# A change to a kernel

A Trainium2 kernel in Tile for eight cores. Each change is traced through the code before it is run; then its result is given, and at the end why.

## The inputs

From the reference program:

~~~python
kernel_name = 'mk_decoder_preln_d1_seqx_r8_2ffd64'
~~~

The reference program's inputs, by name, type and shape, before any split over the cores:

~~~text
x: bfloat16 [8, 256, 128]
ctx_1024: bfloat16 [8, 512, 128]
L0_attn_Wq: bfloat16 [128, 128]
L0_attn_Wk: bfloat16 [128, 128]
L0_attn_Wv: bfloat16 [128, 128]
L0_attn_bias_table: bfloat16 [255, 16]
L0_attn_ln_gamma: bfloat16 [128]
L0_attn_ln_beta: bfloat16 [128]
L0_xattn_ln_m_g: bfloat16 [128]
L0_xattn_ln_m_b: bfloat16 [128]
L0_xattn_ln_l_g: bfloat16 [128]
L0_xattn_ln_l_b: bfloat16 [128]
L0_xattn_Wq: bfloat16 [128, 1024]
L0_xattn_Wkv: bfloat16 [128, 2048]
L0_xattn_Wout: bfloat16 [1024, 128]
L0_ffn_Wg: bfloat16 [8, 128]
L0_ffn_W1: bfloat16 [8, 128, 512]
L0_ffn_W2: bfloat16 [8, 256, 128]
~~~

## The kernel

This version passes the check below.

~~~python
import concourse.bass as bass
from concourse import mybir
F32 = mybir.dt.float32
F16 = mybir.dt.float16
BF16 = mybir.dt.bfloat16
U32 = mybir.dt.uint32
ALU = mybir.AluOpType
ACT = mybir.ActivationFunctionType
AX = mybir.AxisListType
EPS = 1e-5
CAP = 640
QS = 0.125 ** 0.5
def input_shard_spec():
    return {
        "x": (("core_a", "core_b", "hbm"), None, None),
        "ctx_1024": (("core_a", "core_b", "hbm"), None, None),
    }
def kernel(tc, ins, outs):
    nc = tc.nc
    x_d, c_d, out = ins["x"], ins["ctx_1024"], outs[0]
    from contextlib import ExitStack
    with ExitStack() as es:
        sb = es.enter_context(tc.sbuf_pool(name="sb", bufs=1))
        wk = es.enter_context(tc.sbuf_pool(name="wk", bufs=2))
        hp = es.enter_context(tc.sbuf_pool(name="hp", bufs=8))
        dr = es.enter_context(tc.tile_pool(name="dr", bufs=1, space=bass.MemoryType.DRAM))
        pss = es.enter_context(tc.psum_pool(name="pss", bufs=2))
        psv = es.enter_context(tc.psum_pool(name="psv", bufs=3))
        psa = es.enter_context(tc.psum_pool(name="psa", bufs=1))
        def sc_tile():
            return pss.tile([128, 1024], F32, name="sc")
        def ms_tile(shape, dt=F32):
            return psv.tile(shape, dt, name="pv")
        def pv_tile(shape, dt=F32):
            return psv.tile(shape, dt, name="pv")
        order = es.enter_context(ExitStack())
        order.enter_context(tc.manual_schedule())
        bt = ins["L0_attn_bias_table"]
        ext = dr.tile([255, 16], BF16, name="ext")
        nc.scalar.dma_start(out=ext[0:127, :], in_=bt[128:255, :])
        nc.scalar.dma_start(out=ext[127:255, :], in_=bt[254:255, :].to_broadcast([128, 16]))
        nc.scalar.preload_act_table_set("natural_log_exp_and_others")
        pid = nc.vector.partition_id()
        warm = sb.tile([128, 256], BF16, name="warm")
        idf = sb.tile([128, 128], F32, name="idf")
        hm = sb.tile([128, 16], F32, name="hm")
        ones_b = sb.tile([128, 128], BF16, name="ones_b")
        tri = sb.tile([128, 128], BF16, name="tri")
        ramp = sb.tile([128, 16], F32, name="ramp")
        iot = sb.tile([128, 8], F32, name="iot")
        idh = sb.tile([128, 128], F16, name="idh")
        idb = sb.tile([128, 128], BF16, name="idb")
        mhalf = sb.tile([128, 1], F32, name="mhalf")
        va = sb.tile([128, 2, 16, 9], F16, name="va")
        v2 = sb.tile([128, 6, 16, 65], F16, name="v2")
        q2 = sb.tile([128, 2, 8, 128], F16, name="q2")
        epst = sb.tile([128, 2], F32, name="epst")
        rows = {}
        nc.vector.memset(warm[:], 0.0)
        nc.gpsimd.memset(hm[:], 1.0)
        nc.gpsimd.affine_select(out=hm[:], in_=hm[:], compare_op=ALU.is_ge, fill=0.0, base=0,
                                pattern=[[-8, 16]], channel_multiplier=1)
        nc.gpsimd.affine_select(out=hm[:], in_=hm[:], compare_op=ALU.is_ge, fill=0.0, base=7,
                                pattern=[[8, 16]], channel_multiplier=-1)
        nc.gpsimd.memset(idf[:], 1.0)
        nc.gpsimd.affine_select(out=idf[:], in_=idf[:], compare_op=ALU.is_equal, fill=0.0, base=0,
                                pattern=[[-1, 128]], channel_multiplier=1)
        nc.gpsimd.memset(va[:, :, :, 8:9], 1.0)
        nc.gpsimd.memset(v2[:, :, :, 64:65], 1.0)
        nc.gpsimd.memset(mhalf[:], -0.5)
        nc.gpsimd.memset(ones_b[:], 1.0)
        nc.vector.memset(epst[:, 0:1], EPS)
        x = sb.tile([128, 2, 128], BF16, name="x")
        nc.sync.dma_start(out=x[:], in_=x_d.rearrange("o (n p) d -> p (o n) d", p=128))
        w1 = sb.tile([128, 3, 128], BF16, name="w1")
        for k, nm in enumerate(("Wq", "Wk", "Wv")):
            nc.sync.dma_start(out=w1[:, k, :], in_=ins["L0_attn_" + nm][:, :])
        c = sb.tile([128, 4, 128], BF16, name="c")
        nc.sync.dma_start(out=c[:], in_=c_d.rearrange("o (p n) d -> p (o n) d", p=128))
        tb1 = sb.tile([128, 128, 16], BF16, name="tb1")
        tb0 = sb.tile([128, 128, 16], BF16, name="tb0")
        a1 = bt[:, :]
        nc.sync.dma_start(out=tb1[:], in_=bass.AP(a1.tensor, a1.offset, [[16, 128], [16, 128], [1, 16]]))
        aff = sb.tile([4, 128], BF16, name="aff")
        for k, nm in enumerate(("m_g", "m_b", "l_g", "l_b")):
            nc.sync.dma_start(out=aff[k:k + 1, :], in_=ins["L0_xattn_ln_" + nm].rearrange("(o d) -> o d", o=1))
        a0 = ext[:, :]
        nc.sync.dma_start(out=tb0[:], in_=bass.AP(a0.tensor, a0.offset, [[16, 128], [16, 128], [1, 16]]))
        cbc = sb.tile([128, 16], BF16, name="cbc")
        nc.sync.dma_start(out=cbc[:], in_=bt[254:255, :].to_broadcast([128, 16]))
        for nm in ("L0_attn_ln_gamma", "L0_attn_ln_beta"):
            rows[nm] = sb.tile([128, 128], BF16, name="bc" + nm)
            nc.sync.dma_start(out=rows[nm][:],
                              in_=ins[nm].rearrange("(o d) -> o d", o=1).to_broadcast([128, 128]))
        wkv = sb.tile([128, 2048], BF16, name="wkv")
        nc.sync.dma_start(out=wkv[:], in_=ins["L0_xattn_Wkv"][:, :])
        wq2 = sb.tile([128, 1024], BF16, name="wq2")
        nc.sync.dma_start(out=wq2[:], in_=ins["L0_xattn_Wq"][:, :])
        wg = sb.tile([8, 128], BF16, name="wg")
        nc.sync.dma_start(out=wg[:], in_=ins["L0_ffn_Wg"][:, :])
        wout = sb.tile([128, 8, 128], BF16, name="wout")
        nc.sync.dma_start(out=wout[:], in_=ins["L0_xattn_Wout"].rearrange("(c p) d -> p c d", p=128))
        fw1 = sb.tile([128, 8, 512], BF16, name="fw1")
        nc.sync.dma_start(out=fw1[:], in_=ins["L0_ffn_W1"].rearrange("e d f -> d e f"))
        fw2 = sb.tile([128, 8, 2, 128], BF16, name="fw2")
        nc.sync.dma_start(out=fw2[:], in_=ins["L0_ffn_W2"].rearrange("e (c p) d -> p e c d", p=128))
        gam, bet = rows["L0_attn_ln_gamma"], rows["L0_attn_ln_beta"]
        def ln_stats(srcs, tag):
            n = len(srcs)
            st = wk.tile([128, n, 6], F32, name="st" + tag)
            mv = wk.tile([128, n, 2], F32, name="mv" + tag)
            for t in range(n):
                nc.vector.bn_stats(st[:, t, :], srcs[t])
            for t in range(n):
                nc.vector.bn_aggr(mv[:, t, :], st[:, t, :])
            lv = wk.tile([128, n], F32, name="lv" + tag)
            rs = wk.tile([128, n], F32, name="rs" + tag)
            nc.scalar.activation(lv[:], mv[:, :, 1], ACT.Ln, bias=epst[:, 0:1])
            nc.scalar.activation(rs[:], lv[:], ACT.Exp, scale=-0.5)
            return mv, rs
        def ln_stats_pow(src, tag, second=False):
            st = wk.tile([128, 6], F32, name="st" + tag)
            mv = wk.tile([128, 1, 2], F32, name="mv" + tag)
            nc.vector.bn_stats(st[:], src)
            nc.vector.bn_aggr(mv[:, 0, :], st[:])
            ve = wk.tile([128, 1], F32, name="ve" + tag)
            if second:
                nc.vector.tensor_scalar(ve[:], mv[:, 0, 1:2], 1.0 + EPS, EPS * EPS, ALU.mult, ALU.add)
            else:
                nc.vector.tensor_scalar(ve[:], mv[:, 0, 1:2], EPS, None, ALU.add)
            rs = wk.tile([128, 1], F32, name="rs" + tag)
            nc.gpsimd.tensor_tensor(rs[:], ve[:], mhalf[:], op=ALU.pow)
            return mv, rs
        def ln_apply(eng, dst, src, mv, rs, t):
            eng.tensor_scalar(dst, src, mv[:, t, 0:1], rs[:, t:t + 1], ALU.subtract, ALU.mult)
        wp = pv_tile([128, 256])
        def warm_into(p, n):
            for _ in range(n):
                nc.tensor.matmul(p[:, 0:256], warm[:, 0:128], warm[:], start=True, stop=True)
        def warm_ms(n):
            warm_into(ms_tile([128, 256]), n)
        def warm_up(n):
            for _ in range(n):
                nc.tensor.matmul(wp[:], warm[:, 0:128], warm[:], start=True, stop=True)
        warm_up(13)
        m4 = sb.tile([128, 4], F32, name="m4")
        mask = sb.tile([128, 4, 128], F16, name="mask")
        nc.vector.tensor_reduce(m4[:], hm[:].rearrange("p (g j) -> p j g", j=4), axis=AX.X, op=ALU.add)
        nc.vector.tensor_copy(mask[:], m4[:].unsqueeze(2).to_broadcast([128, 4, 128]))
        idb_p = ms_tile([128, 3, 128], BF16)
        mv, rs = ln_stats([x[:, 0, :], x[:, 1, :]], "x")
        nc.vector.tensor_copy(idb[:], idf[:])
        h = sb.tile([128, 2, 128], F32, name="h")
        for t in range(2):
            ln_apply(nc.vector, h[:, t, :], x[:, t, :], mv, rs, t)
        for k in range(3):
            nc.tensor.transpose(idb_p[:, k, :], w1[:, k, :], idb[:])
        wT = sb.tile([128, 3, 128], BF16, name="wT")
        nc.scalar.copy(wT[:], idb_p[:])
        hT_p = pv_tile([128, 2, 128])
        for t in range(2):
            nc.tensor.transpose(hT_p[:, t, :], h[:, t, :], idf[:])
        warm_up(2)
        stc = sb.tile([128, 4, 6], F32, name="stc")
        mvc = sb.tile([128, 4, 2], F32, name="mvc")
        lvc = sb.tile([128, 4], F32, name="lvc")
        rsc = sb.tile([128, 4], F32, name="rsc")
        nc.vector.bn_stats(stc[:, 0, :], c[:, 0, :])
        hTh = sb.tile([128, 256], F16, name="hTh")
        hTr = sb.tile([128, 2, 128], F16, name="hTr")
        hTl = sb.tile([128, 2, 128], F16, name="hTl")
        nc.vector.tensor_copy(hTh[:], hT_p[:].rearrange("p a b -> p (a b)"))
        qk_p = ms_tile([128, 2, 256])
        for k in range(2):
            nc.tensor.matmul(qk_p[:, k, :], wT[:, k, :], hTh[:], start=True, stop=True)
        warm_up(4)
        nc.vector.bn_stats(stc[:, 1, :], c[:, 1, :])
        q1 = sb.tile([128, 2, 128], F16, name="q1")
        k1 = sb.tile([128, 256], F16, name="k1")
        nc.vector.tensor_copy(q1[:].rearrange("p a b -> p (a b)"), qk_p[:, 0, :])
        nc.scalar.copy(k1[:], qk_p[:, 1, :])
        nc.scalar.copy(hTr[:], hT_p[:, :, ::-1])
        qbd = sb.tile([128, 2, 4, 128], F16, name="qbd")
        pt1 = {}
        def s1_mask(it):
            nc.vector.tensor_tensor(qbd[:, it], q1[:, it, :].unsqueeze(1).to_broadcast([128, 4, 128]), mask[:], op=ALU.mult)
        def s1_scores(it, gp, jt):
            s = sc_tile()
            for k in range(2):
                rows_ = slice(64 * gp + 32 * k, 64 * gp + 32 * k + 32)
                nc.tensor.matmul(s[:, k * 512:(k + 1) * 512], k1[rows_, jt * 128:(jt + 1) * 128],
                                 qbd[rows_, it].rearrange("p a b -> p (a b)"), start=True, stop=True)
            pt = sb.tile([128, 8, 128], F16, name="pt1_%d%d%d" % (it, gp, jt))
            nc.scalar.activation(pt[:].rearrange("p a c -> p (a c)"), s[:], ACT.Exp, scale=128 ** -0.5)
            pt1[it, gp, jt] = pt
        vr = sb.tile([128, 2, 2, 16, 8], F16, name="vr")
        def values():
            p = ms_tile([128, 2, 128])
            for t in range(2):
                nc.tensor.matmul(p[:, t, :], hTh[:, t * 128:(t + 1) * 128], wT[:, 2, :], start=True, stop=True)
            p2_ = pv_tile([128, 2, 128])
            for t in range(2):
                nc.tensor.matmul(p2_[:, t, :], hTr[:, t, :], wT[:, 2, :], start=True, stop=False)
                nc.tensor.matmul(p2_[:, t, :], hTl[:, t, :], wT[:, 2, :], start=False, stop=True)
            vp = p2_[:].rearrange("p t (h c) -> p t h c", c=8)
            nc.vector.tensor_copy(vr[:, :, 0], vp)
            for t in range(2):
                nc.vector.bn_aggr(mvc[:, t, :], stc[:, t, :])
            nc.vector.tensor_tensor(vr[:, :, 1], vp, vr[:, :, 0], op=ALU.subtract)
            for t in range(2, 4):
                nc.vector.bn_aggr(mvc[:, t, :], stc[:, t, :])
            nc.vector.tensor_copy(va[:, :, :, 0:8], p[:].rearrange("p t (h c) -> p t h c", c=8))
        cz = sb.tile([128, 4, 128], F32, name="cz")
        kvT = sb.tile([128, 768], F16, name="kvT")
        affT = sb.tile([128, 4], F32, name="affT")
        mg, mb, lg, lb = [affT[:, k:k + 1] for k in range(4)]
        def ctx_norm():
            nc.scalar.activation(lvc[:], mvc[:, :, 1], ACT.Ln, bias=epst[:, 0:1])
            nc.scalar.activation(rsc[:], lvc[:], ACT.Exp, scale=-0.5)
            for t in range(4):
                ln_apply(nc.gpsimd if t == 3 else nc.vector, cz[:, t, :], c[:, t, :], mvc, rsc, t)
        def ctx_transpose():
            af_p = pv_tile([128, 4], BF16)
            nc.tensor.transpose(af_p[:], aff[:], idb[0:4, 0:4])
            nc.vector.tensor_copy(affT[:], af_p[:])
        def ctx_transpose_b():
            cT_p = ms_tile([128, 4, 128])
            for t in range(4):
                nc.tensor.transpose(cT_p[:, t, :], cz[:, t, :], idf[:])
            nc.scalar.activation(kvT[:, 0:512], cT_p[:].rearrange("p a b -> p (a b)"), ACT.Identity, bias=mb, scale=mg)
        xb = sb.tile([128, 2, 128], F32, name="xb")
        accb = {}
        def warm_acc(n):
            if not accb:
                accb[0] = psa.tile([128, 2, 2, 16, 8], F32, name="acc")
            for _ in range(n):
                nc.tensor.matmul(accb[0][:, 0].rearrange("p a b c -> p (a b c)"), warm[:, 0:128], warm[:],
                                 start=True, stop=True, skip_group_check=True)
        def bias_head(hd):
            b_p = accb[0]
            nc.tensor.matmul(b_p[:, :, :, hd, :], tb0[:, :, hd], vr[:, :, :, hd, :],
                             start=(hd == 0), stop=False, skip_group_check=True)
            nc.tensor.matmul(b_p[:, 0, :, hd, :], tb1[:, :, hd], vr[:, 1, :, hd, :],
                             start=False, stop=(hd == 15), skip_group_check=True)
        bias = sb.tile([128, 2, 16, 8], F32, name="bias")
        far = sb.tile([128, 16, 8], F32, name="far")
        def bias_far():
            p = pv_tile([128, 16, 8])
            for hl in range(2):
                nc.tensor.matmul(p[:], ones_b[:], vr[:, 0, hl], start=(hl == 0), stop=(hl == 1))
            nc.vector.tensor_tensor(far[:], p[:], cbc[:].unsqueeze(2).to_broadcast([128, 16, 8]), op=ALU.mult)
        def bias_far_add():
            nc.vector.tensor_tensor(bias[:, 1], bias[:, 1], far[:], op=ALU.add)
        def bias_evac():
            b_p = accb[0]
            nc.vector.tensor_copy(bias[:], b_p[:, :, 0])
            nc.vector.tensor_tensor(bias[:], bias[:], b_p[:, :, 1], op=ALU.add)
        rec = sb.tile([128, 2, 2, 16], F32, name="rec")
        x1 = sb.tile([128, 2, 128], F32, name="x1")
        latl = sb.tile([128, 256], F16, name="latl")
        kT = sb.tile([128, 8, 768], F16, name="kT")
        st8 = {}
        def s1_pv(it):
            op = st8["op", it] = pv_tile([128, 16, 9])
            for hd in range(16):
                for jt in range(2):
                    nc.tensor.matmul(op[:, hd, :], pt1[it, hd // 8, jt][:, hd % 8, :], va[:, jt, hd, :],
                                     start=(jt == 0), stop=(jt == 1))
        def s1_norm_a(it):
            op = st8["op", it]
            nc.vector.reciprocal(rec[:, 0, it, :], op[:, :, 8])
            o1 = st8["o1", it] = wk.tile([128, 128], F32, name="o1")
            o1v = o1[:].rearrange("p (h c) -> p h c", c=8)
            nc.vector.tensor_tensor(o1v, op[:, :, 0:8], rec[:, 0, it, :].unsqueeze(2).to_broadcast([128, 16, 8]),
                                    op=ALU.mult)
            nc.vector.tensor_tensor(o1v, o1v, bias[:, it], op=ALU.add)
            mv, rs = st8["mv", it] = ln_stats_pow(o1[:], "o")
            nc.vector.scalar_tensor_tensor(o1[:], o1[:], mv[:, 0, 0:1], gam[:], ALU.subtract, ALU.mult)
        def s1_norm_b(it):
            mv, rs = st8["mv", it]
            nc.vector.scalar_tensor_tensor(x1[:, it, :], st8["o1", it][:], rs[:, 0:1], xb[:, it, :], ALU.mult, ALU.add)
            st8["ml", it] = ln_stats_pow(x1[:, it, :], "l", second=True)
        def latent_z(it):
            mv, rs = st8["ml", it]
            z = st8["z", it] = wk.tile([128, 128], F32, name="z")
            ln_apply(nc.vector, z[:], x1[:, it, :], mv, rs, 0)
        def latent_a(it):
            z = st8["z", it]
            zT_p = ms_tile([128, 128])
            nc.tensor.transpose(zT_p[:], z[:], idf[:])
            cols = slice(it * 128, (it + 1) * 128)
            hi = kvT[:, 512 + it * 128:512 + (it + 1) * 128]
            latf = wk.tile([128, 128], F32, name="latf")
            nc.vector.tensor_scalar(latf[:], zT_p[:], lg, lb, ALU.mult, ALU.add)
            nc.vector.tensor_copy(hi, latf[:])
            nc.vector.tensor_tensor(latl[:, cols], latf[:], hi, op=ALU.subtract)
        def q2_mm(it, half):
            cols = slice(it * 128, (it + 1) * 128)
            hi = kvT[:, 512 + it * 128:512 + (it + 1) * 128]
            p = st8["q", it, half] = pv_tile([128, 4, 128])
            for k in range(4):
                pr = half * 4 + k
                nc.tensor.matmul(p[:, k, :], wq2[:, pr * 128:(pr + 1) * 128], hi, start=(k == 0), stop=False,
                                 skip_group_check=True)
            for k in range(4):
                pr = half * 4 + k
                nc.tensor.matmul(p[:, k, :], wq2[:, pr * 128:(pr + 1) * 128], latl[:, cols], start=False, stop=(k == 3),
                                 skip_group_check=True)
        def q2_ev(it, half, eng=0):
            p = st8["q", it, half]
            dst = q2[:, it, half * 4:half * 4 + 4, :]
            if eng:
                nc.scalar.activation(dst, p[:], ACT.Copy, scale=QS)
            else:
                nc.vector.tensor_scalar(dst, p[:], QS, None, ALU.mult)
        def s1_finish(it):
            s1_pv(it)
            s1_norm_a(it)
            s1_norm_b(it)
        def latent(it):
            latent_z(it)
            latent_a(it)
            for half in range(2):
                q2_mm(it, half)
                q2_ev(it, half)
        def k_ctx(pr, eng):
            p = pv_tile([128, 512])
            nc.tensor.matmul(p[:], wkv[:, pr * 128:(pr + 1) * 128], kvT[:, 0:512], start=True, stop=True)
            (nc.scalar.copy if eng else nc.vector.tensor_copy)(kT[:, pr, 0:512], p[:])
        def kc_unit(j, dummies=0):
            p = sc_tile()
            warm_into(p, dummies)
            for k in range(2):
                pr = 2 * j + k
                nc.tensor.matmul(p[:, k * 512:(k + 1) * 512], wkv[:, pr * 128:(pr + 1) * 128], kvT[:, 0:512],
                                 start=True, stop=True)
            nc.scalar.copy(kT[:, 2 * j:2 * j + 2, 0:512], p[:].rearrange("p (a b) -> p a b", a=2))
        def v_unit(jt):
            p = sc_tile()
            for hf in range(2):
                nc.tensor.matmul(p[:, hf * 512:(hf + 1) * 512], kvT[:, jt * 128:(jt + 1) * 128],
                                 wkv[:, 1024 + hf * 512:1024 + (hf + 1) * 512], start=True, stop=True)
            nc.scalar.copy(v2[:, jt, :, 0:64], p[:].rearrange("p (h c) -> p h c", c=64))
        def k_lat_half(it, half, eng=0):
            lo = 512 + it * 128
            p = pv_tile([128, 4, 128])
            for k in range(4):
                pr = half * 4 + k
                nc.tensor.matmul(p[:, k, :], wkv[:, pr * 128:(pr + 1) * 128], kvT[:, lo:lo + 128],
                                 start=True, stop=True)
            (nc.scalar.copy if eng else nc.vector.tensor_copy)(kT[:, half * 4:half * 4 + 4, lo:lo + 128], p[:])
        def k_lat(it):
            for half in range(2):
                k_lat_half(it, half)
        def v_proj(jt, hf, eng=0):
            p = pv_tile([128, 512])
            nc.tensor.matmul(p[:], kvT[:, jt * 128:(jt + 1) * 128],
                             wkv[:, 1024 + hf * 512:1024 + (hf + 1) * 512], start=True, stop=True)
            (nc.scalar.copy if eng else nc.vector.tensor_copy)(v2[:, jt, hf * 8:(hf + 1) * 8, 0:64],
                                                               p[:].rearrange("p (h c) -> p h c", c=64))
        ptA, ptB = {}, {}
        def s2_ctx(it, pr):
            s = sc_tile()
            for jt in range(4):
                for r in range(2):
                    rows_ = slice(64 * r, 64 * r + 64)
                    nc.tensor.matmul(s[:, r * 512 + jt * 128:r * 512 + (jt + 1) * 128],
                                     kT[rows_, pr, jt * 128:(jt + 1) * 128], q2[rows_, it, pr, :], start=True, stop=True)
            pt = sb.tile([128, 2, 4, 128], F16, name="ptA%d_%d" % (it, pr))
            nc.scalar.activation(pt[:].rearrange("p a b c -> p (a b c)"), s[:], ACT.Exp, scale=0.125 / QS)
            ptA[it, pr] = pt
        def s2_lat(it, pp):
            s = sc_tile()
            for k in range(2):
                pr = pp * 2 + k
                for j2 in range(2):
                    for r in range(2):
                        rows_ = slice(64 * r, 64 * r + 64)
                        o = r * 512 + k * 256 + j2 * 128
                        nc.tensor.matmul(s[:, o:o + 128], kT[rows_, pr, 512 + j2 * 128:512 + (j2 + 1) * 128],
                                         q2[rows_, it, pr, :], start=True, stop=True)
            pt = sb.tile([128, 2, 2, 2, 128], F16, name="ptB%d_%d" % (it, pp))
            nc.scalar.activation(pt[:].rearrange("p a b c d -> p (a b c d)"), s[:], ACT.Exp, scale=0.125 / QS)
            ptB[it, pp] = pt
        def p2(it, pr, r, jt):
            return ptA[it, pr][:, r, jt, :] if jt < 4 else ptB[it, pr // 2][:, r, pr % 2, jt - 4, :]
        x2 = sb.tile([128, 2, 128], F32, name="x2")
        accs = {}
        pooled = set()
        def pv_part(it, pp, ks, tag=""):
            n = len(ks)
            op = pv_tile([128, 2 * n, 65])
            for i, k in enumerate(ks):
                pr = 2 * pp + k
                for r in range(2):
                    for jt in range(6):
                        nc.tensor.matmul(op[:, 2 * i + r, :], p2(it, pr, r, jt), v2[:, jt, 2 * pr + r, :],
                                         start=(jt == 0), stop=(jt == 5))
            lo = 4 * pp + 2 * ks[0]
            rc = rec[:, 1, it, lo:lo + 2 * n]
            nc.vector.reciprocal(rc, op[:, :, 64])
            o = wk.tile([128, 2 * n, 64], F32, name="o2" + tag)
            nc.vector.tensor_tensor(o[:], op[:, :, 0:64], rc.unsqueeze(2).to_broadcast([128, 2 * n, 64]), op=ALU.mult)
            st8["o", it, pp, ks[0]] = o
        def ms_warm(n):
            p = ms_tile([128, 512])
            warm_into(p, n)
            return p
        def tr_part(it, pp, ks, tag="", dummies=0):
            n = len(ks)
            o = st8["o", it, pp, ks[0]]
            oT_p = ms_warm(dummies)[:, 0:n * 128].rearrange("p (a b) -> p a b", b=128)
            for i in range(n):
                nc.tensor.transpose(oT_p[:, i, :], o[:, 2 * i:2 * i + 2, :].rearrange("p r c -> p (r c)"), idf[:])
            oT = wk.tile([128, 2, n, 128], F16, name="oT" + tag)
            nc.vector.tensor_copy(oT[:, 0], oT_p)
            nc.vector.tensor_tensor(oT[:, 1], oT_p, oT[:, 0], op=ALU.subtract)
            for i, k in enumerate(ks):
                st8["oT", it, pp, k] = oT, i
        def out_pv(it, pp, pool=True):
            pv_part(it, pp, [0, 1])
            if not pool:
                return
            ov = st8["o", it, pp, 0][:].rearrange("p (k r) c -> p k (r c)", r=2)
            pooled.add((it, pp))
            oh = st8["oh", it, pp] = wk.tile([128, 2, 2, 128], F16, name="o2h")
            nc.gpsimd.tensor_copy(oh[:, 0], ov)
            nc.gpsimd.tensor_tensor(oh[:, 1], ov, oh[:, 0], op=ALU.subtract)
        def out_tr(it, pp, dummies=0):
            if (it, pp) not in pooled:
                return tr_part(it, pp, [0, 1], "", dummies)
            oh = st8["oh", it, pp]
            oT_p = ms_tile([128, 2, 2, 128], F16)
            for hl in range(2):
                for k in range(2):
                    nc.tensor.transpose(oT_p[:, hl, k, :], oh[:, hl, k, :], idh[:])
            oT = wk.tile([128, 2, 2, 128], F16, name="oT")
            nc.vector.tensor_copy(oT[:], oT_p[:])
            for k in range(2):
                st8["oT", it, pp, k] = oT, k
        def out_w(it, pp, ks=(0, 1)):
            first = not accs
            if first:
                accs[0] = psa.tile([128, 2, 128], F32, name="acc")
            for k in ks:
                oT, i = st8["oT", it, pp, k]
                for hl in range(2):
                    nc.tensor.matmul(accs[0][:, it, :], oT[:, hl, i, :], wout[:, 2 * pp + k, :],
                                     start=(first and k == 0 and hl == 0), stop=(pp == 3 and k == 1 and hl == 1),
                                     skip_group_check=True)
            if pp == 3 and ks[-1] == 1:
                nc.vector.tensor_tensor(x2[:, it, :], accs[0][:, it, :], x1[:, it, :], op=ALU.add)
                if it == 1:
                    accs.clear()
        def s2_out(it, pp):
            out_pv(it, pp)
            out_tr(it, pp)
            out_w(it, pp)
        wgT = sb.tile([128, 8], F32, name="wgT")
        tTh = sb.tile([128, 256], F16, name="tTh")
        mx = sb.tile([128, 2, 8], F32, name="mx")
        oh = sb.tile([128, 2, 2, 8], BF16, name="oh")
        gw = sb.tile([128, 2, 2, 8], F32, name="gw")
        w = sb.tile([128, 2, 8], F32, name="w")
        df = sb.tile([128, 2, 1], F32, name="df")
        def router(it, dummies=0):
            xT_p = ms_warm(dummies)[:, 0:128]
            nc.tensor.transpose(xT_p, x2[:, it, :], idf[:])
            st = wk.tile([128, 6], F32, name="stt")
            nc.vector.bn_stats(st[:], x2[:, it, :])
            xTf = wk.tile([128, 128], F32, name="xTf")
            nc.vector.tensor_copy(xTf[:], xT_p)
            st8["xT", it] = xTf, st
        def router_s(it):
            xTf, st = st8["xT", it]
            mv = wk.tile([128, 1, 2], F32, name="mvt")
            nc.vector.bn_aggr(mv[:, 0, :], st[:])
            ve = wk.tile([128, 1], F32, name="vet")
            nc.vector.tensor_scalar(ve[:], mv[:, 0, 1:2], EPS, None, ALU.add)
            rs = wk.tile([128, 1], F32, name="rst")
            nc.gpsimd.tensor_tensor(rs[:], ve[:], mhalf[:], op=ALU.pow)
            st8["rt", it] = mv, rs
        def router_2(it, dummies=0):
            xTf, st = st8["xT", it]
            lg_p = ms_warm(dummies)[:, 0:8]
            nc.tensor.matmul(lg_p, xTf[:], wgT[:], start=True, stop=True)
            ix = wk.tile([128, 8], U32, name="ix")
            nc.vector.max_with_indices(mx[:, it, :], ix[:], lg_p)
            nc.vector.tensor_tensor(oh[:, it], iot[:].unsqueeze(1).to_broadcast([128, 2, 8]),
                                    ix[:, 0:2].unsqueeze(2).to_broadcast([128, 2, 8]), op=ALU.is_equal)
        def router_z(it):
            mv, rs = st8["rt", it]
            tz = st8["tz"] = wk.tile([128, 128], F32, name="tz")
            ln_apply(nc.vector, tz[:], x2[:, it, :], mv, rs, 0)
        def router_t(it, dummies=0):
            p = pv_tile([128, 512])
            warm_into(p, dummies)
            nc.tensor.transpose(p[:, 0:128], st8["tz"][:], idf[:])
            nc.vector.tensor_copy(tTh[:, it * 128:(it + 1) * 128], p[:, 0:128])
        def router_b(it):
            router_z(it)
            router_t(it)
        def gates_a(it):
            nc.vector.tensor_scalar(df[:, it], mx[:, it, 0:1], mx[:, it, 1:2], 0.5, ALU.subtract, ALU.mult)
        def gates_b(it):
            mv, rs = st8["rt", it]
            th = wk.tile([128, 1], F32, name="th")
            nc.scalar.activation(th[:], df[:, it], ACT.Tanh, scale=rs[:, 0:1])
            gt = wk.tile([128, 2, 1], F32, name="gt")
            nc.gpsimd.tensor_scalar(gt[:, 0], th[:], 0.5, 0.5, ALU.mult, ALU.add)
            nc.gpsimd.tensor_scalar(gt[:, 1], th[:], -0.5, 0.5, ALU.mult, ALU.add)
            nc.gpsimd.tensor_tensor(gw[:, it], oh[:, it], gt[:].to_broadcast([128, 2, 8]), op=ALU.mult)
            nc.gpsimd.tensor_tensor(w[:, it], gw[:, it, 0], gw[:, it, 1], op=ALU.add)
        def gates(it):
            gates_a(it)
            gates_b(it)
        wm = sb.tile([128, 2, 8], F32, name="wm")
        rmask = sb.tile([128, 8], F32, name="rmask")
        good = sb.tile([128, 64], F32, name="good")
        gmin = sb.tile([128, 1], BF16, name="gmin")
        def flags():
            rv = rec[:].rearrange("p a b c -> p (a b c)")
            lo_ok = wk.tile([128, 64], F32, name="lo_ok")
            nc.vector.tensor_scalar(lo_ok[:], rv, 1.0 / 6e4, None, ALU.is_ge)
            nc.vector.scalar_tensor_tensor(good[:], rv, 1.0, lo_ok[:], ALU.is_le, ALU.mult)
        def flags_b():
            nc.vector.tensor_reduce(gmin[:], good[:], axis=AX.X, op=ALU.min)
        cnts = [sb.tile([128, 10], F32, name="cnt%d" % k) for k in range(2)]
        calls = [sb.tile([128, 8, 10], F32, name="call%d" % k) for k in range(2)]
        yb = sb.tile([128, 2, 128], BF16, name="yb")
        every = [sb.tile([128, 8, 128], BF16, name="every%d" % t) for t in range(2)]
        group = [list(range(8))]
        block, free = ExitStack(), []
        def send(cc, sem, dst, src):
            cc.remote_dma_broadcast_einops(dst[:], src, remote_sem=sem, repeat="R p f -> S p R f")
        def open_block():
            cc = block.enter_context(tc.collective(replica_groups=group, sems=3,
                                                   shared_outs=[calls[0][:], every[0][:], every[1][:]]))
            free.extend([cc, list(cc.sems)])
        def exchange(dst, src):
            if free:
                cc, sems = free
                sem = sems.pop(0)
                send(cc, sem, dst, src[:])
                cc.wait_inc(sem, 16, acquire=[dst[:]])
            else:
                with tc.collective(replica_groups=group, shared_outs=[dst[:]], sems=1) as cc:
                    send(cc, cc.sems[0], dst, src[:])
                    cc.wait_inc(cc.sems[0], 16, acquire=[dst[:]])
            return dst
        def outputs():
            if not free:
                open_block()
                free[1].pop(0)
            cc, sems = free
            for t in range(2):
                combine(t)
                send(cc, sems[t], every[t], yb[:, t, :])
            for t in range(2):
                cc.wait_inc(sems[t], 16, acquire=[every[t][:]])
                for half in range(2):
                    (nc.scalar if half and t else nc.sync).dma_start(
                        out=out[half * 4:half * 4 + 4, t * 128:(t + 1) * 128, :].rearrange("r p d -> p r d"),
                        in_=every[t][:, half * 4:half * 4 + 4, :])
            block.close()
            free.clear()
        def counts(flagged, dummies=0):
            cnt_p = ms_warm(dummies)
            for t in range(2):
                for k in range(2):
                    nc.tensor.matmul(cnt_p[:, 0:8], ones_b[:], oh[:, t, k, :], start=(t == 0 and k == 0),
                                     stop=(t == 1 and k == 1))
            nc.tensor.matmul(cnt_p[:, 8:9], ones_b[:], gmin[:], start=True, stop=True)
            cnt = cnts[flagged]
            nc.vector.tensor_copy(cnt[:, 0:9], cnt_p[:, 0:9])
            return exchange(calls[flagged], cnt)
        def positions():
            pos_p = ms_tile([128, 2, 8])
            for k in range(2):
                nc.tensor.matmul(pos_p[:, 0, :], tri[:], oh[:, 0, k, :], start=(k == 0), stop=(k == 1))
            for k in range(2):
                nc.tensor.matmul(pos_p[:, 1, :], tri[:], oh[:, 1, k, :], start=(k == 0), stop=False)
                nc.tensor.matmul(pos_p[:, 1, :], ones_b[:], oh[:, 0, k, :], start=False, stop=(k == 1))
            pos = sb.tile([128, 2, 8], F32, name="pos")
            nc.vector.tensor_copy(pos[:], pos_p[:])
            return pos
        def weights(call, pos):
            ctmp = sb.tile([128, 8, 8], F32, name="ctmp")
            nc.vector.tensor_tensor(ctmp[:], call[:, :, 0:8].rearrange("p r e -> p e r"),
                                    rmask[:].unsqueeze(1).to_broadcast([128, 8, 8]), op=ALU.mult)
            base = sb.tile([128, 8], F32, name="base")
            nc.vector.tensor_reduce(base[:], ctmp[:], axis=AX.X, op=ALU.add)
            nc.vector.tensor_tensor(pos[:], pos[:], base[:].unsqueeze(1).to_broadcast([128, 2, 8]), op=ALU.add)
            nc.vector.scalar_tensor_tensor(wm[:], pos[:], float(CAP) - 0.5, w[:], ALU.is_lt, ALU.mult)
        ye = sb.tile([128, 2, 8, 128], F16, name="ye")
        yr = sb.tile([128, 8, 128], F16, name="yr")
        def up(t, e2):
            h_p = sc_tile()
            for k in range(2):
                for f in range(4):
                    o = (f // 2) * 512 + k * 256 + (f % 2) * 128
                    nc.tensor.matmul(h_p[:, o:o + 128], fw1[:, 2 * e2 + k, f * 128:(f + 1) * 128],
                                     tTh[:, t * 128:(t + 1) * 128], start=True, stop=True)
            ge = wk.tile([128, 512], F16, name="ge")
            nc.scalar.activation(ge[:], h_p[:, 0:512], ACT.Gelu)
            st8["h", t, e2] = h_p, ge
        def gate(t, e2):
            h_p, ge = st8["h", t, e2]
            he = st8["he", t, e2] = hp.tile([128, 4, 128], F16, name="he")
            nc.vector.tensor_tensor(he[:].rearrange("p a b -> p (a b)"), h_p[:, 512:1024], ge[:], op=ALU.mult)
        def gate_sb(t, e2, eng):
            h_p, ge = st8["h", t, e2]
            gg = wk.tile([128, 512], F16, name="gg")
            nc.scalar.copy(gg[:], h_p[:, 512:1024])
            he = st8["he", t, e2] = hp.tile([128, 4, 128], F16, name="he")
            st8["gg"] = lambda: eng.tensor_tensor(he[:].rearrange("p a b -> p (a b)"), gg[:], ge[:], op=ALU.mult)
        def gate_mul():
            st8.pop("gg")()
        def down(t, e4):
            y_p = pv_tile([128, 4, 128])
            for k in range(4):
                for f in range(2):
                    nc.tensor.matmul(y_p[:, k, :], st8["he", t, 2 * e4 + k // 2][:, 2 * (k % 2) + f, :],
                                     fw2[:, 4 * e4 + k, f, :], start=(f == 0), stop=(f == 1))
            st8["y", t, e4] = y_p
        def down_ev(t, e4):
            nc.scalar.copy(yr[:, 4 * e4:4 * e4 + 4, :], st8["y", t, e4][:])
        def scale_ps(t, e4):
            es_ = slice(4 * e4, 4 * e4 + 4)
            nc.vector.tensor_tensor(ye[:, t, es_, :], st8["y", t, e4][:],
                                    wm[:, t, es_].unsqueeze(2).to_broadcast([128, 4, 128]), op=ALU.mult)
        def scale_sb(t):
            nc.gpsimd.tensor_tensor(ye[:, t, 0:4, :], yr[:, 0:4, :],
                                    wm[:, t, 0:4].unsqueeze(2).to_broadcast([128, 4, 128]), op=ALU.mult)
            for e in range(4, 8):
                nc.scalar.activation(ye[:, t, e, :], yr[:, e, :], ACT.Copy, scale=wm[:, t, e:e + 1])
        def experts(t):
            for e4 in range(2):
                for e2 in (2 * e4, 2 * e4 + 1):
                    up(t, e2)
                    gate(t, e2)
                down(t, e4)
                scale_ps(t, e4)
        def combine(t):
            f_p = psa.tile([128, 128], F32, name="acc")
            for e in range(8):
                nc.tensor.matmul(f_p[:], idh[:], ye[:, t, e, :], start=(e == 0), stop=(e == 7))
            nc.vector.tensor_tensor(yb[:, t, :], f_p[:], x2[:, t, :], op=ALU.add)
        def safe_exp(dst, scores, n, scale):
            m = wk.tile([128, 1], F32, name="m")
            nc.vector.tensor_reduce(m[:], scores, axis=AX.X, op=ALU.max)
            nm = wk.tile([128, 1], F32, name="nm")
            nc.vector.tensor_scalar(nm[:], m[:], -scale, None, ALU.mult)
            pe = wk.tile([128, 6, 128], F16, name="pe")
            nc.scalar.activation(pe[:, 0:n].rearrange("p a b -> p (a b)"), scores, ACT.Exp, bias=nm[:, 0:1],
                                 scale=scale)
            tp = ms_tile([128, 6, 128], F16)
            for j in range(n):
                nc.tensor.transpose(tp[:, j, :], pe[:, j, :], idh[:])
            for j in range(n):
                nc.vector.tensor_copy(dst[j], tp[:, j, :])
        def safe_attention():
            for it in range(2):
                for hd in range(16):
                    s = sc_tile()
                    rows_ = slice(hd // 4 * 32, hd // 4 * 32 + 32)
                    nc.tensor.matmul(s[:, 0:256], qbd[rows_, it, hd % 4, :], k1[rows_, :], start=True, stop=True)
                    safe_exp([pt1[it, hd // 8, jt][:, hd % 8, :] for jt in range(2)], s[:, 0:256], 2, 128 ** -0.5)
                s1_finish(it)
                latent(it)
            for it in range(2):
                k_lat(it)
                for hf in range(2):
                    v_proj(4 + it, hf)
            for it in range(2):
                for hd in range(16):
                    pr, r = hd // 2, hd % 2
                    s = sc_tile()
                    for a, b in ((0, 512), (512, 768)):
                        nc.tensor.matmul(s[:, a:b], q2[64 * r:64 * r + 64, it, pr, :], kT[64 * r:64 * r + 64, pr, a:b],
                                         start=True, stop=True)
                    safe_exp([p2(it, pr, r, jt) for jt in range(6)], s[:, 0:768], 6, 0.125 / QS)
                for pp in range(4):
                    s2_out(it, pp)
        s1_mask(0)
        s1_scores(0, 0, 0)
        nc.vector.tensor_tensor(hTl[:], hT_p[:, :, ::-1], hTr[:], op=ALU.subtract)
        s1_scores(0, 0, 1)
        for t in range(2, 4):
            nc.vector.bn_stats(stc[:, t, :], c[:, t, :])
        values()
        warm_acc(4)
        s1_mask(1)
        s1_scores(0, 1, 0)
        warm_acc(2)
        for hd in range(4):
            bias_head(hd)
        ctx_norm()
        s1_scores(0, 1, 1)
        for hd in range(4, 12):
            bias_head(hd)
        nc.gpsimd.tensor_tensor(xb[:], x[:], bet[:].unsqueeze(1).to_broadcast([128, 2, 128]), op=ALU.add)
        s1_scores(1, 0, 0)
        for hd in range(12, 16):
            bias_head(hd)
        s1_scores(1, 0, 1)
        ctx_transpose()
        bias_evac()
        s1_pv(0)
        s1_norm_a(0)
        s1_scores(1, 1, 0)
        ctx_transpose_b()
        s1_scores(1, 1, 1)
        nc.gpsimd.tensor_copy(idh[:], idf[:])
        s1_norm_b(0)
        warm_acc(1)
        kc_unit(0)
        latent_z(0)
        bias_far()
        kc_unit(1)
        bias_far_add()
        latent_a(0)
        kc_unit(2)
        v_proj(0, 0)
        q2_mm(0, 0)
        q2_ev(0, 0, 1)
        s1_pv(1)
        s2_ctx(0, 0)
        s1_norm_a(1)
        s2_ctx(0, 1)
        q2_mm(0, 1)
        q2_ev(0, 1)
        s1_norm_b(1)
        v_proj(1, 0)
        warm_acc(2)
        s2_ctx(0, 2)
        latent_z(1)
        warm_acc(2)
        s2_ctx(0, 3)
        v_proj(2, 0)
        s2_ctx(0, 4)
        kc_unit(3)
        latent_a(1)
        s2_ctx(0, 5)
        k_lat_half(0, 0)
        k_lat_half(1, 0)
        s2_ctx(0, 6)
        v_proj(3, 0)
        s2_ctx(0, 7)
        v_proj(4, 0)
        v_proj(5, 0)
        s2_lat(0, 0)
        k_lat_half(0, 1)
        s2_lat(0, 1)
        k_lat_half(1, 1)
        out_pv(0, 0)
        q2_mm(1, 0)
        q2_ev(1, 0)
        s2_lat(0, 2)
        v_proj(0, 1)
        nc.gpsimd.affine_select(out=tri[:], in_=ones_b[:], compare_op=ALU.is_gt, fill=0.0, base=0,
                                pattern=[[1, 128]], channel_multiplier=-1)
        nc.gpsimd.memset(ramp[:, 0:8], 1.0)
        nc.gpsimd.memset(ramp[:, 8:16], 0.0)
        nc.gpsimd.iota(iot[:], pattern=[[1, 8]], base=0, channel_multiplier=0, allow_small_or_imprecise_dtypes=True)
        for k in range(2):
            nc.gpsimd.memset(cnts[k][:, 9:10], 0.0)
        open_block()
        q2_mm(1, 1)
        q2_ev(1, 1)
        v_proj(1, 1, 1)
        s2_lat(0, 3)
        out_pv(0, 1)
        v_proj(2, 1)
        wgs = sb.tile([8, 1], F32, name="wgs")
        wgc = sb.tile([8, 128], F32, name="wgc")
        nc.vector.tensor_reduce(wgs[:], wg[:], axis=AX.X, op=ALU.add)
        nc.vector.tensor_scalar(wgs[:], wgs[:], 1.0 / 128, None, ALU.mult)
        nc.vector.tensor_scalar(wgc[:], wg[:], wgs[:, 0:1], None, ALU.subtract)
        v_proj(3, 1, 1)
        out_tr(0, 0)
        s2_lat(1, 0)
        s2_ctx(1, 0)
        v_proj(4, 1)
        v_proj(5, 1)
        out_pv(0, 2)
        out_w(0, 0)
        p = ms_tile([128, 8])
        nc.tensor.transpose(p[:], wgc[:], idf[0:8, 0:8])
        nc.vector.tensor_copy(wgT[:], p[:])
        out_tr(0, 1)
        s2_ctx(1, 1)
        s2_lat(1, 1)
        out_pv(0, 3)
        nc.vector.tensor_copy(rmask[:], ramp[:, bass.ds(8 - pid, 8)])
        out_w(0, 1)
        out_tr(0, 2)
        s2_ctx(1, 2)
        s2_ctx(1, 3)
        out_pv(1, 0, False)
        out_w(0, 2)
        out_tr(0, 3)
        s2_lat(1, 2)
        s2_ctx(1, 4)
        out_pv(1, 1, False)
        out_w(0, 3)
        out_tr(1, 0)
        s2_ctx(1, 5)
        out_tr(1, 1)
        s2_lat(1, 3)
        out_w(1, 0)
        router(0)
        router_s(0)
        out_w(1, 1)
        router_2(0)
        gates_a(0)
        router_z(0)
        out_pv(1, 2, False)
        s2_ctx(1, 6)
        s2_ctx(1, 7)
        router_t(0)
        pv_part(1, 3, [0], "a")
        out_tr(1, 2)
        pv_part(1, 3, [1], "b")
        tr_part(1, 3, [0], "a")
        up(0, 0)
        gate_sb(0, 0, nc.gpsimd)
        gate_mul()
        tr_part(1, 3, [1], "b")
        out_w(1, 2)
        out_w(1, 3, [0])
        out_w(1, 3, [1])
        router(1)
        up(0, 1)
        gate_sb(0, 1, nc.vector)
        flags()
        flags_b()
        up(0, 2)
        router_s(1)
        router_2(1)
        gate_mul()
        gate_sb(0, 2, nc.vector)
        call = counts(0)
        router_z(1)
        gate_mul()
        up(0, 3)
        router_t(1, 1)
        gate_sb(0, 3, nc.vector)
        up(1, 0)
        gates_a(1)
        gates_b(0)
        gates_b(1)
        up(1, 1)
        gate_mul()
        gate(1, 0)
        down(0, 0)
        gate(1, 1)
        up(1, 2)
        down_ev(0, 0)
        up(1, 3)
        gate(1, 2)
        pos = positions()
        down(0, 1)
        down_ev(0, 1)
        gate(1, 3)
        down(1, 0)
        weights(call, pos)
        scale_sb(0)
        scale_ps(1, 0)
        down(1, 1)
        scale_ps(1, 1)
        gsum = sb.tile([128, 1], F32, name="gsum")
        gint = sb.tile([128, 1], mybir.dt.int32, name="gint")
        outputs()
        nc.vector.tensor_reduce(gsum[:], call[:, :, 8], axis=AX.X, op=ALU.add)
        nc.vector.tensor_copy(gint[:], gsum[:])
~~~

## The check

Each version is built for the chip and then run in the instruction-level simulator with its race detector on. The run must end, and the outputs must be finite and agree with the reference within bounds. A version can fail by a data race, a semaphore race, a deadlock, NaN or inf, wrong values, a read of memory that it has not written, or a refusal by the build. The simulator fills memory that was never written with NaN and refuses most reads of bytes that still belong to an earlier tile. Tile gives a tile its slot at its first write; tiles of one tag take their slots in the order in which the code first writes them, while other ready work may be reordered; a deadlock over slots is found when the kernel is built.

## Change 1, to the kernel above

~~~diff
--- before.py
+++ after.py
@@ -548,14 +548,20 @@
                     send(cc, cc.sems[0], dst, src[:])
                     cc.wait_inc(cc.sems[0], 16, acquire=[dst[:]])
             return dst
+        sent = set()
+        def output(t):
+            combine(t)
+            send(free[0], free[1][t], every[t], yb[:, t, :])
+            sent.add(t)
         def outputs():
             if not free:
                 open_block()
                 free[1].pop(0)
             cc, sems = free
             for t in range(2):
-                combine(t)
-                send(cc, sems[t], every[t], yb[:, t, :])
+                if t not in sent:
+                    combine(t)
+                    send(cc, sems[t], every[t], yb[:, t, :])
             for t in range(2):
                 cc.wait_inc(sems[t], 16, acquire=[every[t][:]])
                 for half in range(2):
@@ -564,6 +570,7 @@
                         in_=every[t][:, half * 4:half * 4 + 4, :])
             block.close()
             free.clear()
+            sent.clear()
         def counts(flagged, dummies=0):
             cnt_p = ms_warm(dummies)
             for t in range(2):
@@ -594,24 +601,28 @@
             nc.vector.scalar_tensor_tensor(wm[:], pos[:], float(CAP) - 0.5, w[:], ALU.is_lt, ALU.mult)
         ye = sb.tile([128, 2, 8, 128], F16, name="ye")
         yr = sb.tile([128, 8, 128], F16, name="yr")
-        def up(t, e2):
-            h_p = sc_tile()
+        def up(t, e2, apart=False):
+            if apart:
+                halves = [ms_tile([128, 512]) for _ in range(2)]
+            else:
+                h_p = sc_tile()
+                halves = [h_p[:, 0:512], h_p[:, 512:1024]]
             for k in range(2):
                 for f in range(4):
-                    o = (f // 2) * 512 + k * 256 + (f % 2) * 128
-                    nc.tensor.matmul(h_p[:, o:o + 128], fw1[:, 2 * e2 + k, f * 128:(f + 1) * 128],
+                    o = k * 256 + (f % 2) * 128
+                    nc.tensor.matmul(halves[f // 2][:, o:o + 128], fw1[:, 2 * e2 + k, f * 128:(f + 1) * 128],
                                      tTh[:, t * 128:(t + 1) * 128], start=True, stop=True)
             ge = wk.tile([128, 512], F16, name="ge")
-            nc.scalar.activation(ge[:], h_p[:, 0:512], ACT.Gelu)
-            st8["h", t, e2] = h_p, ge
+            nc.scalar.activation(ge[:], halves[0][:, 0:512], ACT.Gelu)
+            st8["h", t, e2] = halves[1], ge
         def gate(t, e2):
             h_p, ge = st8["h", t, e2]
             he = st8["he", t, e2] = hp.tile([128, 4, 128], F16, name="he")
-            nc.vector.tensor_tensor(he[:].rearrange("p a b -> p (a b)"), h_p[:, 512:1024], ge[:], op=ALU.mult)
+            nc.vector.tensor_tensor(he[:].rearrange("p a b -> p (a b)"), h_p[:, 0:512], ge[:], op=ALU.mult)
         def gate_sb(t, e2, eng):
             h_p, ge = st8["h", t, e2]
             gg = wk.tile([128, 512], F16, name="gg")
-            nc.scalar.copy(gg[:], h_p[:, 512:1024])
+            nc.scalar.copy(gg[:], h_p[:, 0:512])
             he = st8["he", t, e2] = hp.tile([128, 4, 128], F16, name="he")
             st8["gg"] = lambda: eng.tensor_tensor(he[:].rearrange("p a b -> p (a b)"), gg[:], ge[:], op=ALU.mult)
         def gate_mul():
@@ -630,10 +641,14 @@
             nc.vector.tensor_tensor(ye[:, t, es_, :], st8["y", t, e4][:],
                                     wm[:, t, es_].unsqueeze(2).to_broadcast([128, 4, 128]), op=ALU.mult)
         def scale_sb(t):
-            nc.gpsimd.tensor_tensor(ye[:, t, 0:4, :], yr[:, 0:4, :],
-                                    wm[:, t, 0:4].unsqueeze(2).to_broadcast([128, 4, 128]), op=ALU.mult)
-            for e in range(4, 8):
-                nc.scalar.activation(ye[:, t, e, :], yr[:, e, :], ACT.Copy, scale=wm[:, t, e:e + 1])
+            for e4 in range(2):
+                es_ = slice(4 * e4, 4 * e4 + 4)
+                nc.gpsimd.tensor_tensor(ye[:, t, es_, :], yr[:, es_, :],
+                                        wm[:, t, es_].unsqueeze(2).to_broadcast([128, 4, 128]), op=ALU.mult)
+        def scale_act(t, e4):
+            for k in range(4):
+                e = 4 * e4 + k
+                nc.scalar.activation(ye[:, t, e, :], st8["y", t, e4][:, k, :], ACT.Copy, scale=wm[:, t, e:e + 1])
         def experts(t):
             for e4 in range(2):
                 for e2 in (2 * e4, 2 * e4 + 1):
@@ -642,7 +657,7 @@
                 down(t, e4)
                 scale_ps(t, e4)
         def combine(t):
-            f_p = psa.tile([128, 128], F32, name="acc")
+            f_p = ms_tile([128, 128])
             for e in range(8):
                 nc.tensor.matmul(f_p[:], idh[:], ye[:, t, e, :], start=(e == 0), stop=(e == 7))
             nc.vector.tensor_tensor(yb[:, t, :], f_p[:], x2[:, t, :], op=ALU.add)
@@ -772,18 +787,18 @@
         s2_lat(0, 3)
         out_pv(0, 1)
         v_proj(2, 1)
+        v_proj(3, 1, 1)
+        v_proj(4, 1)
+        v_proj(5, 1, 1)
+        s2_lat(1, 0)
+        out_tr(0, 0)
+        out_pv(0, 2)
+        s2_ctx(1, 0)
         wgs = sb.tile([8, 1], F32, name="wgs")
         wgc = sb.tile([8, 128], F32, name="wgc")
         nc.vector.tensor_reduce(wgs[:], wg[:], axis=AX.X, op=ALU.add)
         nc.vector.tensor_scalar(wgs[:], wgs[:], 1.0 / 128, None, ALU.mult)
         nc.vector.tensor_scalar(wgc[:], wg[:], wgs[:, 0:1], None, ALU.subtract)
-        v_proj(3, 1, 1)
-        out_tr(0, 0)
-        s2_lat(1, 0)
-        s2_ctx(1, 0)
-        v_proj(4, 1)
-        v_proj(5, 1)
-        out_pv(0, 2)
         out_w(0, 0)
         p = ms_tile([128, 8])
         nc.tensor.transpose(p[:], wgc[:], idf[0:8, 0:8])
@@ -811,13 +826,13 @@
         out_w(1, 0)
         router(0)
         router_s(0)
+        out_pv(1, 2, False)
+        s2_ctx(1, 6)
         out_w(1, 1)
+        s2_ctx(1, 7)
         router_2(0)
         gates_a(0)
         router_z(0)
-        out_pv(1, 2, False)
-        s2_ctx(1, 6)
-        s2_ctx(1, 7)
         router_t(0)
         pv_part(1, 3, [0], "a")
         out_tr(1, 2)
@@ -827,46 +842,47 @@
         gate_sb(0, 0, nc.gpsimd)
         gate_mul()
         tr_part(1, 3, [1], "b")
+        gates_b(0)
+        up(0, 1)
+        gate_sb(0, 1, nc.gpsimd)
+        gate_mul()
         out_w(1, 2)
         out_w(1, 3, [0])
         out_w(1, 3, [1])
+        up(0, 2)
+        gate_sb(0, 2, nc.vector)
         router(1)
-        up(0, 1)
-        gate_sb(0, 1, nc.vector)
+        router_s(1)
+        up(0, 3)
+        router_2(1)
+        gates_a(1)
+        gates_b(1)
         flags()
         flags_b()
-        up(0, 2)
-        router_s(1)
-        router_2(1)
-        gate_mul()
-        gate_sb(0, 2, nc.vector)
         call = counts(0)
         router_z(1)
         gate_mul()
-        up(0, 3)
-        router_t(1, 1)
         gate_sb(0, 3, nc.vector)
+        router_t(1)
+        gate_mul()
+        down(0, 0)
+        down_ev(0, 0)
+        pos = positions()
         up(1, 0)
-        gates_a(1)
-        gates_b(0)
-        gates_b(1)
+        weights(call, pos)
+        scale_sb(0)
         up(1, 1)
-        gate_mul()
         gate(1, 0)
-        down(0, 0)
-        gate(1, 1)
-        up(1, 2)
-        down_ev(0, 0)
-        up(1, 3)
-        gate(1, 2)
-        pos = positions()
         down(0, 1)
         down_ev(0, 1)
+        gate(1, 1)
+        up(1, 2, True)
+        down(1, 0)
+        gate(1, 2)
+        up(1, 3)
+        scale_act(1, 0)
         gate(1, 3)
-        down(1, 0)
-        weights(call, pos)
-        scale_sb(0)
-        scale_ps(1, 0)
+        output(0)
         down(1, 1)
         scale_ps(1, 1)
         gsum = sb.tile([128, 1], F32, name="gsum")
~~~

### Trace

1. The diff, hunk by hunk.
 - `output(t)` and the set `sent`: one early `combine` and `send` on `free[1][t]`, from `yb[:, t, :]` into `every[t]`. `outputs()` skips a `t` already sent.
 - `up(..., apart)`: two `pv` tiles of [128, 512] F32 (one bank each) may replace the two-bank `sc` tile. `gate` and `gate_sb` read columns 0:512 of the second half.
 - `scale_sb(t)`: both halves of `yr` and `ye` go through GpSimd. New `scale_act` has ScalarE read `y_p` directly.
 - `combine`: `f_p` moves from psa tag `acc` to psv tag `pv`.
 - The `v_proj(3..5, 1)`, `out_tr(0, 0)` and `out_pv(0, 2)` block is reordered ahead of `wgs`/`wgc`.
 - `out_pv(1, 2)`, `s2_ctx(1, 6)` and `s2_ctx(1, 7)` move among `out_w(1, 1)` and `router_2(0)`.
 - The expert tail is reordered: gates, counts, `down`, `positions`, `weights`, `scale_sb`, `output(0)`.

2. Semaphores. `open_block()` stores `[cc, list(cc.sems)]`, three semaphores. `counts(0)` reaches `exchange`, where `sem = sems.pop(0)` shortens the stored list to two. `output(0)` then uses `free[1][0]`. In `outputs()`, t=0 is in `sent`; t=1 sends on `sems[1]`; the waits are `sems[0]` and `sems[1]` for 16 each. Each semaphore carries one send and one wait, the same pairing as before the change. `combine(1)` writes `yb[:, 1, :]`, disjoint from the `yb[:, 0, :]` being sent.

3. PSUM space. pss holds 2 tiles of 4096 bytes per partition, 4 banks; psv holds 3 banks; psa holds 1 (2*2*16*8*4 = 2048 bytes). The [128, 512] F32 halves are 2048 bytes and `f_p` is 512, so the total stays at 8 banks.

4. Could the `pv` ring lock with the halves in it? From the tail, in order of first write: `router_t(1)` slot a, Y00 b, positions c, Y01 a, half0 b, half1 c, Y10 a, `f_p` for t=0 b, Y11 c, `f_p` for t=1 a. Y00 is read by `down_ev(0, 0)` before half0; positions is copied before half1; Y01 is read by `down_ev(0, 1)` before Y10. half0 is read by the Gelu inside `up(1, 2, True)`, and half1 by `gate(1, 2)`, before Y11. Y10 is read by `scale_act(1, 0)` before the last `f_p`. Every last reader precedes the reusing write, so no slot cycle forms.

5. The `sc`, `ge` and `gg` rings, two slots each. `ge` goes to up(0,0) 0, up(0,1) 1, up(0,2) 0, up(0,3) 1, up(1,0) 0, up(1,1) 1, up(1,2) 0, up(1,3) 1. The multiplies for (0,0) and (0,1) are issued directly after their `gate_sb`. The one for (0,2) is popped by the `gate_mul()` after `router_z(1)`, and the one for (0,3) by the `gate_mul()` after `router_t(1)`. `gate(1, 0)` precedes `up(1, 2, True)`, and `gate(1, 1)` precedes `up(1, 3)`. `st8["gg"]` is never overwritten while pending. The `he` tag takes 8 tiles in 8 slots.

6. The attention reorder. `out_pv(0, 2)` reads `v2[:, 0:6]` for heads 8 to 11; `v_proj(0..5, 1)` are now all issued before it, and `s2_lat(0, 2)` made its `ptB`. Tag `o2h` has two slots: `out_tr(0, 0)` reads slot 0 before `out_pv(0, 2)` rewrites it. `out_w(0, 0)` still follows its `oT`.

7. Gates and flags. `gates_b(0)` reads `df` from `gates_a(0)`, `rs` from `router_s(0)`, and `oh` and `mx` from `router_2(0)`; all come earlier. `gates_b(1)` follows `router_s(1)`, `router_2(1)` and `gates_a(1)`. `flags()` reads the whole of `rec`, whose last part comes from `pv_part(1, 3, [1], "b")`, already issued. `counts(0)` follows `flags_b()`.

8. Operand legality. GpSimd in `scale_sb` touches `yr`, `wm` and `ye`, all SBUF, which suits the PSUM page of the Trainium skill: GpSimd cannot access PSUM. `scale_act` reads PSUM from ScalarE with a [128, 1] scale, which is legal.

9. Who writes `yr` before `scale_sb(0)` reads it? `yr` is `sb.tile([128, 8, 128], F16, name="yr")`, and its only writer is `nc.scalar.copy(yr[:, 4 * e4:4 * e4 + 4, :], ...)` in `down_ev`. `down_ev(0, 0)` writes experts 0 to 3; `down_ev(0, 1)` writes experts 4 to 7. The new order is `down(0, 0)`, `down_ev(0, 0)`, `pos = positions()`, `up(1, 0)`, `weights(call, pos)`, `scale_sb(0)`, `up(1, 1)`, `gate(1, 0)`, `down(0, 1)`, `down_ev(0, 1)`.
 - The first trip in `scale_sb(0)`, e4=0, reads `yr[:, 0:4, :]`, which is written.
 - The second and last trip, e4=1, reads `yr[:, 4:8, :]`, 1024 bytes per partition from byte 1024 of the tile. No instruction before it in the code has written them.
 - In the previous version `scale_sb(0)` stood after `down_ev(0, 1)`, so both halves existed by then.

10. Could dependency tracking still put the copy first? Dependencies follow the traced order of accesses. A read traced before the write makes `down_ev(0, 1)` wait for the read (write after read), so the wrong order is enforced, on every core and every schedule. It is not a race, since that edge orders the pair. No earlier call fills the bytes: `experts` and `safe_attention` are not called in the printed body, and `yr` sits in a pool with `bufs=1` under its own name. The bytes therefore hold the simulator's NaN fill when GpSimd reads them.

11. What follows downstream. `ye[:, 0, 4:8, :]` would become NaN times `wm`, `combine(0)` would sum it into `f_p`, and `yb[:, 0, :]` would carry it to all cores. That is a consequence; the earlier event is the read of unwritten bytes.

12. Remaining places. `scale_act(1, 0)` and `scale_ps(1, 1)` read `y_p` tiles written by `down(1, 0)` and `down(1, 1)` just before. `output(0)` needs `ye[:, 0]` only, so t=1 adds no further fault.

13. Weighing. Slots, semaphores and banks close. One fault remains and is certain on every schedule: the e4=1 trip of `scale_sb(0)` reads the half of `yr` that `down_ev(0, 1)` only writes later. The forecast is a failure by a read of never-written memory, with NaN in the output as its sequel should the read itself go unreported.

Verdict before the run: it reads memory that it has not written, or goes out of bounds (chance of passing: 3 in 100).

### Result

The version read memory that it had not written, or went out of bounds.

~~~text
concourse.bass_interp.WorkerFailure: Worker process crashed during simulation: 1 (exit code 1), 2 (exit code 1), 3 (exit code 1), 4 (exit code 1), 5 (exit code 1), 6 (exit code 1), 7 (exit code 1), 8 (exit code 1)
Worker 1 raised RuntimeError: Attempt to read data for sbuf tensor yr_279 (id: 83) accessed memory that's uninitialized
(The other workers' errors are in this exception's `raised`, and on stderr.)
~~~

## Trying a fix

Step 9 found this fault: the message's `yr_279` (id 83) is the tile `yr`, whose second half is read by `scale_sb(0)` before `down_ev(0, 1)` fills it. The call must follow that copy and still precede `output(0)`; moving it keeps both GpSimd multiplies.

~~~diff
--- before.py
+++ after.py
@@ -871,9 +871,9 @@
         up(1, 0)
         weights(call, pos)
-        scale_sb(0)
         up(1, 1)
         gate(1, 0)
         down(0, 1)
         down_ev(0, 1)
+        scale_sb(0)
         gate(1, 1)
         up(1, 2, True)
~~~

Both `down_ev` calls now precede `scale_sb(0)`, so each half of `yr` is written before its read, and `weights` still supplies `wm`. `output(0)` still follows both multiplies. No tile or semaphore count changes, and PSUM stays at 8 banks. The remaining risk is a fault that the crash hid, likeliest in the early send on `free[1][0]` or in the `pv` ring; the order of last readers and the one send per semaphore speak against it. Chance of passing: 91 in 100.

The patched version passed the check.

The patched version passed, so no fault that the check can see hid behind the first; it was not run on a chip. The patch cures the fault, since both halves of `yr` are written before `scale_sb(0)` reads them. In the code, the GpSimd multiply of experts 0 to 3 no longer stands ahead of `up(1, 1)` and `down(0, 1)`. Placing only that half there would be another mend, which no run tested.

## Why change 1 failed

By the check and the message, this read of SBUF bytes that nothing had written stopped the run. Tile's dependencies follow code order, so a later write cannot supply an earlier read. Before the change, `scale_sb(0)` stood after both `down_ev` calls, and that order protected its reads. It already read all of `yr` then, experts 4 to 7 through ScalarE; the move of the call made the fault, not the change of engine.

A chip would give wrong values too (not run): GpSimd would scale whatever those bytes held, and `combine(0)` would sum it into the output.

The trace in hindsight. Step 9 decided it, by listing the sole writer of `yr` against the new call order; step 10 rightly excluded a race, because the later copy must wait for the read. The ring in step 4, the `ge` alternation in step 5 and the pop leaving two semaphores in step 2 also hold. Step 7 names one operand wrongly: `gates_b(0)` does not read `mx`; `gates_a(0)` does, after `router_2(0)`, so the conclusion on order stands. The result settles the doubt left in step 13: the read itself is reported. That slots, semaphores and the other reorderings are sound is supported by the patched version, which differs from the failing one in the place of one line.

To carry over. When the call of a helper that reads a staging tile is moved, list the writer of each part that the helper reads and check that all of them precede the new call.
